# A change to a kernel

A Trainium2 kernel in Tile for eight cores. Each change is traced through the code before it is run; then its result is given, and at the end why.

## The reference

~~~python
import numpy as np
import jax
import jax.numpy as jnp
def _softmax(x, axis=-1):
    return jax.nn.softmax(x, axis=axis)
def _gelu(x):
    return jax.nn.gelu(x, approximate=True)
def _silu(x):
    return jax.nn.silu(x)
def _sigmoid(x):
    return jax.nn.sigmoid(x)
def _layernorm(x, axis=-1, eps=1e-05):
    m = jnp.mean(x, axis=axis, keepdims=True)
    v = jnp.var(x, axis=axis, keepdims=True)
    return (x - m) / jnp.sqrt(v + eps)
def _scatter_add(tgt, idx, src, axis=0):
    return tgt.at[idx].add(src)
def _segment_sum(src, seg, n):
    return jax.ops.segment_sum(src, seg, n)
kernel_name = 'mk_seq_preln_d1_jaxref_r8_57d99f'
def setup_float32(seed: int=0):
    np.random.seed(seed)
    _w = jnp.asarray
    def _L0_attn_setup():
        import jax, jax.numpy as jnp
        import numpy as np
        D = 128
        HEAD_DIM = 64
        NHEADS = D // HEAD_DIM
        def _attention(x, wq_w, wq_b, wk_w, wk_b, wv_w, wv_b, wo_w, wo_b):
            B, S, _ = x.shape
            q = x @ wq_w.T + wq_b
            k = x @ wk_w.T + wk_b
            v = x @ wv_w.T + wv_b
            q = q.reshape(B, S, NHEADS, HEAD_DIM).transpose(0, 2, 1, 3)
            k = k.reshape(B, S, NHEADS, HEAD_DIM).transpose(0, 2, 1, 3)
            v = v.reshape(B, S, NHEADS, HEAD_DIM).transpose(0, 2, 1, 3)
            scale = jnp.sqrt(jnp.asarray(HEAD_DIM, dtype=x.dtype))
            logits = jnp.einsum('bhik,bhjk->bhij', q, k) / scale
            A = jax.nn.softmax(logits, axis=-1)
            preout = jnp.einsum('bhij,bhjd->bhid', A, v)
            preout = preout.transpose(0, 2, 1, 3).reshape(B, S, D)
            return preout @ wo_w.T + wo_b
        key = jax.random.key(0)
        ks = jax.random.split(key, 9)
        B, S = (4, 256)
        scale = 1.0 / np.sqrt(D)
        inp = {'x': jax.random.normal(ks[0], (B, S, D), dtype=jnp.float32)}
        names = ['wq', 'wk', 'wv', 'wo']
        for i, n in enumerate(names):
            inp[n + '_w'] = jax.random.normal(ks[1 + 2 * i], (D, D), dtype=jnp.float32) * scale
            inp[n + '_b'] = jax.random.normal(ks[2 + 2 * i], (D,), dtype=jnp.float32) * scale
        return inp
    _L0_attn_in = _L0_attn_setup()
    def _L0_ffn_setup():
        import jax, jax.numpy as jnp
        import numpy as np
        BLOCK = 16
        _GRID = jnp.array([0.0, 0.5, 1.0, 1.5, 2.0, 3.0, 4.0, 6.0], dtype=jnp.float32)
        _MID = jnp.array([0.25, 0.75, 1.25, 1.75, 2.5, 3.5, 5.0], dtype=jnp.float32)
        def fp4_quant_dequant(x):
            shape = x.shape
            xb = x.reshape(shape[:-1] + (shape[-1] // BLOCK, BLOCK))
            scale = jnp.max(jnp.abs(xb), axis=-1, keepdims=True) / 6.0
            scale = jnp.maximum(scale, jnp.float32(1e-12))
            xn = xb / scale
            idx = jnp.searchsorted(_MID, jnp.abs(xn))
            q = _GRID[idx] * jnp.sign(xn) * scale
            return q.reshape(shape)
        def fp4_linear(x, w):
            xq = fp4_quant_dequant(x)
            wq = fp4_quant_dequant(w)
            return jnp.einsum('bsk,nk->bsn', xq, wq)
        key = jax.random.key(0)
        k1, k2, k3, k4 = jax.random.split(key, 4)
        H, I = (128, 352)
        x = jax.random.normal(k1, (4, 512, H), dtype=jnp.float32)
        w_gate = jax.random.normal(k2, (I, H), dtype=jnp.float32) * 0.02
        w_up = jax.random.normal(k3, (I, H), dtype=jnp.float32) * 0.02
        w_down = jax.random.normal(k4, (H, I), dtype=jnp.float32) * 0.02
        return {'x': x, 'w_gate': w_gate, 'w_up': w_up, 'w_down': w_down}
    _L0_ffn_in = _L0_ffn_setup()
    _d = {'L0_attn_x': _L0_attn_in['x'], 'L0_attn_wq_w': _L0_attn_in['wq_w'], 'L0_attn_wq_b': _L0_attn_in['wq_b'], 'L0_attn_wk_w': _L0_attn_in['wk_w'], 'L0_attn_wk_b': _L0_attn_in['wk_b'], 'L0_attn_wv_w': _L0_attn_in['wv_w'], 'L0_attn_wv_b': _L0_attn_in['wv_b'], 'L0_attn_wo_w': _L0_attn_in['wo_w'], 'L0_attn_wo_b': _L0_attn_in['wo_b'], 'L0_ffn_w_gate': _L0_ffn_in['w_gate'], 'L0_ffn_w_up': _L0_ffn_in['w_up'], 'L0_ffn_w_down': _L0_ffn_in['w_down']}
    _x0 = _d['L0_attn_x']
    _d['L0_attn_x'] = jax.random.normal(jax.random.fold_in(jax.random.key(0), 1), (16, 512, 128), dtype=_x0.dtype)
    del _x0
    return _d
def reference_float32(L0_attn_x, L0_attn_wq_w, L0_attn_wq_b, L0_attn_wk_w, L0_attn_wk_b, L0_attn_wv_w, L0_attn_wv_b, L0_attn_wo_w, L0_attn_wo_b, L0_ffn_w_gate, L0_ffn_w_up, L0_ffn_w_down):
    def _L0_attn_ref(x, wq_w, wq_b, wk_w, wk_b, wv_w, wv_b, wo_w, wo_b):
        import jax, jax.numpy as jnp
        import numpy as np
        D = 128
        HEAD_DIM = 64
        NHEADS = D // HEAD_DIM
        def _attention(x, wq_w, wq_b, wk_w, wk_b, wv_w, wv_b, wo_w, wo_b):
            B, S, _ = x.shape
            q = x @ wq_w.T + wq_b
            k = x @ wk_w.T + wk_b
            v = x @ wv_w.T + wv_b
            q = q.reshape(B, S, NHEADS, HEAD_DIM).transpose(0, 2, 1, 3)
            k = k.reshape(B, S, NHEADS, HEAD_DIM).transpose(0, 2, 1, 3)
            v = v.reshape(B, S, NHEADS, HEAD_DIM).transpose(0, 2, 1, 3)
            scale = jnp.sqrt(jnp.asarray(HEAD_DIM, dtype=x.dtype))
            logits = jnp.einsum('bhik,bhjk->bhij', q, k) / scale
            A = jax.nn.softmax(logits, axis=-1)
            preout = jnp.einsum('bhij,bhjd->bhid', A, v)
            preout = preout.transpose(0, 2, 1, 3).reshape(B, S, D)
            return preout @ wo_w.T + wo_b
        return _attention(x, wq_w, wq_b, wk_w, wk_b, wv_w, wv_b, wo_w, wo_b)
    def _L0_ffn_ref(x, w_gate, w_up, w_down):
        import jax, jax.numpy as jnp
        import numpy as np
        BLOCK = 16
        _GRID = jnp.array([0.0, 0.5, 1.0, 1.5, 2.0, 3.0, 4.0, 6.0], dtype=jnp.float32)
        _MID = jnp.array([0.25, 0.75, 1.25, 1.75, 2.5, 3.5, 5.0], dtype=jnp.float32)
        def fp4_quant_dequant(x):
            shape = x.shape
            xb = x.reshape(shape[:-1] + (shape[-1] // BLOCK, BLOCK))
            scale = jnp.max(jnp.abs(xb), axis=-1, keepdims=True) / 6.0
            scale = jnp.maximum(scale, jnp.float32(1e-12))
            xn = xb / scale
            idx = jnp.searchsorted(_MID, jnp.abs(xn))
            q = _GRID[idx] * jnp.sign(xn) * scale
            return q.reshape(shape)
        def fp4_linear(x, w):
            xq = fp4_quant_dequant(x)
            wq = fp4_quant_dequant(w)
            return jnp.einsum('bsk,nk->bsn', xq, wq)
        gate = fp4_linear(x, w_gate)
        y = fp4_linear(x, w_up)
        h = jax.nn.silu(gate) * y
        return fp4_linear(h, w_down)
    x = L0_attn_x
    x = x + _L0_attn_ref(_layernorm(x, axis=-1), L0_attn_wq_w, L0_attn_wq_b, L0_attn_wk_w, L0_attn_wk_b, L0_attn_wv_w, L0_attn_wv_b, L0_attn_wo_w, L0_attn_wo_b)
    x = x + _L0_ffn_ref(_layernorm(x, axis=-1), L0_ffn_w_gate, L0_ffn_w_up, L0_ffn_w_down)
    return x
_drawn_inputs = setup_float32
def setup_float32(seed=0):
    import zlib
    import numpy as np
    out = dict(_drawn_inputs(seed))
    spreads = {}
    factors = {'L0_attn_wq_b': 5.414,
     'L0_attn_wk_b': 8.0,
     'L0_ffn_w_gate': 5.815,
     'L0_ffn_w_up': 5.686,
     'L0_ffn_w_down': 5.723}
    for name, (base, spread) in spreads.items():
        noise = np.random.default_rng([zlib.crc32(name.encode()), seed]).standard_normal(out[name].shape)
        drawn = base * np.exp(spread * noise) if base else spread * noise
        out[name] = jnp.asarray(drawn.astype(out[name].dtype))
    for name, factor in factors.items():
        out[name] = (out[name] * factor).astype(out[name].dtype)
    return out
def setup_inputs():
    return {k: jnp.asarray(v).astype(jnp.bfloat16) for k, v in setup_float32(0).items()}
def reference(**inputs):
    out = reference_float32(**{k: v.astype(jnp.float32) for k, v in inputs.items()})
    return jax.tree.map(lambda v: v.astype(jnp.bfloat16), out)
~~~

## The kernel

This version passes the check below.

~~~python
import concourse.tile as tile
import concourse.bass as bass
from concourse import mybir
F32, F16, BF16 = mybir.dt.float32, mybir.dt.float16, mybir.dt.bfloat16
A = mybir.AluOpType
AF = mybir.ActivationFunctionType
AX = mybir.AxisListType
CORES = ("core_a", "core_b", "hbm")
ONE_DOWN = 1.0 - 2.0**-12
ONES16 = 0.007826805114746094
def input_shard_spec():
    return {
        "L0_attn_x": (CORES, None, None),
        "L0_ffn_w_gate": (CORES, None),
        "L0_ffn_w_up": (CORES, None),
        "L0_ffn_w_down": (("core_a", "core_b"), "hbm"),
    }
def kernel(tc, ins, outs):
    nc = tc.nc
    x_in = ins["L0_attn_x"]
    out = outs[0]
    V, S, G, T = nc.vector, nc.scalar, nc.gpsimd, nc.tensor
    from contextlib import ExitStack
    ctx = ExitStack()
    with ctx:
        cst = ctx.enter_context(tc.sbuf_pool(name="cst", bufs=1))
        wk = ctx.enter_context(tc.sbuf_pool(name="wk", bufs=3))
        ps = ctx.enter_context(tc.psum_pool(name="ps", bufs=2))
        ps1 = ctx.enter_context(tc.psum_pool(name="ps1", bufs=1))
        def pt(tag, shape, dt, name):
            return (ps1 if tag in ("m", "t") else ps).tile(shape, dt, name=name, tag=tag)
        x_sb = cst.tile([128, 2, 4, 128], BF16, name="x_sb")
        w_sb = {n: cst.tile([128, 128], BF16, name=n + "_sb") for n in ("wq", "wk", "wv", "wo")}
        bq = cst.tile([128, 1], BF16, name="bq")
        bk = cst.tile([128, 1], BF16, name="bk")
        bo = cst.tile([128, 1], BF16, name="bo")
        bv = cst.tile([128, 1], BF16, name="bv")
        wf = cst.tile([128, 176], BF16, name="wf")
        V.memset(wf[:], 0.0)
        def load_x(b, eng):
            eng.dma_start(out=x_sb[:, b], in_=x_in[b].rearrange("(p t) f -> p t f", t=4))
        def load_b(t, n, eng):
            with nc.allow_non_contiguous_dma(reason="small bias"):
                eng.dma_start(out=t[:], in_=ins[f"L0_attn_{n}_b"][:].rearrange("(d o) -> d o", o=1))
        load_x(0, nc.sync)
        load_x(1, nc.scalar)
        for n, e in (("wq", nc.sync), ("wk", nc.scalar), ("wv", nc.sync), ("wo", nc.scalar)):
            e.dma_start(out=w_sb[n][:], in_=ins[f"L0_attn_{n}_w"][:, :])
        load_b(bq, "wq", nc.sync)
        load_b(bk, "wk", nc.scalar)
        nc.sync.dma_start(out=wf[0:44, 0:128], in_=ins["L0_ffn_w_gate"][:, :])
        nc.scalar.dma_start(out=wf[44:88, 0:128], in_=ins["L0_ffn_w_up"][:, :])
        nc.sync.dma_start(out=wf[96:128, :], in_=ins["L0_ffn_w_down"][:, :])
        load_b(bv, "wv", nc.sync)
        load_b(bo, "wo", nc.sync)
        idb = cst.tile([128, 128], BF16, name="idb")
        idh = cst.tile([128, 128], F16, name="idh")
        cen = cst.tile([128, 128], BF16, name="cen")
        mhalf = cst.tile([128, 8], F32, name="mhalf")
        qT = cst.tile([128, 2, 2, 512], F16, name="qT")
        kT = cst.tile([128, 2, 2, 512], F16, name="kT")
        va = cst.tile([128, 2, 4, 2, 65], F16, name="va")
        mcz = cst.tile([128, 4, 4, 128], F16, name="mcz")
        hq = cst.tile([128, 8, 384], BF16, name="hq")
        wfq = cst.tile([128, 192], F16, name="wfq")
        def late_consts():
            G.memset(va[:, :, :, :, 64:65], 1.0)
            G.memset(wfq[:, 176:192], 0.0)
            G.memset(cen[:], -1.0 / 128)
            G.affine_select(out=cen[:], in_=cen[:], compare_op=A.not_equal, fill=127.0 / 128, base=0, pattern=[[-1, 128]], channel_multiplier=1)
            G.memset(hq[:].rearrange("p i (c j) -> p i c j", c=2)[:, :, :, 176:192], 0.0)
        bqs = cst.tile([128, 1], F32, name="bqs")
        bkf = cst.tile([128, 1], F32, name="bkf")
        bvf = cst.tile([128, 1], F32, name="bvf")
        bob = cst.tile([128, 128], BF16, name="bob")
        xn = cst.tile([128, 2, 4, 128], F16, name="xn")
        st = cst.tile([128, 8, 6], F32, name="st")
        mv = cst.tile([128, 8, 2], F32, name="mv")
        rs1 = cst.tile([128, 8], F32, name="rs1")
        def ln_stats(b):
            for t in range(4):
                i = b * 4 + t
                V.bn_stats(out=st[:, i, :], in_=x_sb[:, b, t, :])
            if b == 0:
                V.tensor_copy(out=idh[:], in_=idb[:])
            for t in range(4):
                i = b * 4 + t
                V.bn_aggr(out=mv[:, i, :], in_=st[:, i, :])
            sl = slice(b * 4, b * 4 + 4)
            V.tensor_scalar(out=rs1[:, sl], in0=mv[:, sl, 1], scalar1=1e-5, scalar2=None, op0=A.add)
            G.tensor_tensor(out=rs1[:, sl], in0=rs1[:, sl], in1=mhalf[:, sl], op=A.pow)
        def ln_norm(b):
            for t in range(4):
                i = b * 4 + t
                V.tensor_scalar(out=xn[:, b, t, :], in0=x_sb[:, b, t, :], scalar1=mv[:, i, 0:1], scalar2=rs1[:, i:i + 1],
                                op0=A.subtract, op1=A.mult)
        wT = {}
        def w_trans(n):
            p = pt("t", [128, 128], BF16, "p_wt")
            T.transpose(p[:], w_sb[n][:], idb[:])
            wT[n] = cst.tile([128, 128], BF16, name=n + "T")
            S.copy(out=wT[n][:], in_=p[:])
        xT = cst.tile([128, 2, 512], BF16, name="xT")
        xnT = cst.tile([128, 2, 512], F16, name="xnT")
        def x_trans(b):
            p = pt("t", [128, 4, 128], BF16, "p_xT")
            for t in range(4):
                T.transpose(p[:, t, :], x_sb[:, b, t, :], idb[:])
            V.tensor_copy(out=xT[:, b, :], in_=p[:].rearrange("p t f -> p (t f)"))
        def xn_trans(b):
            p = pt("m", [128, 4, 128], F16, "p_xnT")
            for t in range(4):
                T.transpose(p[:, t, :], xn[:, b, t, :], idh[:])
            V.tensor_copy(out=xnT[:, b, :], in_=p[:].rearrange("p t f -> p (t f)"))
        def qk(b):
            pq = pt("X", [128, 512], F32, "p_q")
            T.matmul(pq[:], lhsT=wT["wq"][:], rhs=xnT[:, b, :], start=True, stop=True)
            pk = pt("X", [128, 512], F32, "p_k")
            T.matmul(pk[:], lhsT=wT["wk"][:], rhs=xnT[:, b, :], start=True, stop=True)
            for h in range(2):
                hs = slice(h * 64, h * 64 + 64)
                if b == 0 and h == 0:
                    V.tensor_scalar(out=kT[0:64, b, h, :], in0=pk[hs, :], scalar1=bkf[hs, :], scalar2=None, op0=A.add)
                S.activation(out=qT[0:64, b, h, :], in_=pq[hs, :], func=AF.Identity, scale=0.125, bias=bqs[hs, :])
                if b == 1 or h == 1:
                    S.activation(out=kT[0:64, b, h, :], in_=pk[hs, :], func=AF.Identity, bias=bkf[hs, :])
        def vproj(b):
            pv = pt("o", [128, 4, 2, 64], F32, "p_v")
            for t in range(4):
                T.matmul(pv[:, t].rearrange("p h d -> p (h d)"), lhsT=xnT[:, b, t * 128:(t + 1) * 128], rhs=wT["wv"][:], start=True, stop=True)
            S.copy(out=va[:, b, :, :, 0:64], in_=pv[:])
        on = cst.tile([128, 2, 4, 128], F16, name="on")
        exs = {}
        state = {}
        def att_max(u, steps=range(4)):
            b, h = divmod(u, 2)
            for t in steps:
                pl = pt("L", [128, 512], F32, "pl")
                T.matmul(pl[:], lhsT=qT[:, b, h, t * 128:(t + 1) * 128], rhs=kT[:, b, h, :], start=True, stop=True)
                V.tensor_reduce(out=mcz[:, u, t, 64:65], in_=pl[:], axis=AX.X, op=A.max, negate=True)
        def att_row(u):
            b, h = divmod(u, 2)
            pr = pt("m", [128, 512], F16, "p_mr")
            for t in range(4):
                T.transpose(pr[:, t * 128:(t + 1) * 128], mcz[:, u, t, :], idh[:])
            V.tensor_copy(out=qT[64:65, b, h, :], in_=pr[64:65, :])
        def att_exp(u, steps=range(4)):
            b, h = divmod(u, 2)
            if u not in exs:
                exs[u] = wk.tile([128, 4, 512], F16, name="ex")
            ex = exs[u]
            for t in steps:
                pe = pt("X", [128, 512], F32, "pe")
                T.matmul(pe[:], lhsT=kT[:, b, h, t * 128:(t + 1) * 128], rhs=qT[:, b, h, :], start=True, stop=True)
                state["exp"] = S.activation(out=ex[:, t, :], in_=pe[:], func=AF.Exp)
        def att_out(u):
            b, h = divmod(u, 2)
            ex = exs[u]
            po = pt("o", [128, 4, 65], F32, "p_o")
            for t in range(4):
                for j in range(4):
                    T.matmul(po[:, t, :], lhsT=ex[:, j, t * 128:(t + 1) * 128], rhs=va[:, b, j, h, :], start=(j == 0), stop=(j == 3))
            ri = wk.tile([128, 4, 1], F32, name="ri")
            V.reciprocal(out=ri[:], in_=po[:, :, 64:65])
            V.tensor_tensor(out=on[:, b, :, h * 64:h * 64 + 64], in0=po[:, :, 0:64], in1=ri[:].broadcast_to([128, 4, 64]), op=A.mult)
        wr = cst.tile([128, 8, 184], F16, name="wr")
        wsend = cst.tile([128, 184], F16, name="wsend")
        wdC = cst.tile([128, 4, 32], F16, name="wdC")
        def quant_w():
            v = wf[:].rearrange("p (b k) -> p b k", k=16)
            am = wk.tile([128, 11, 1], F32, name="amw")
            V.tensor_reduce(out=am[:, :, 0], in_=v, axis=AX.X, op=A.max, apply_absolute_value=True)
            s = wk.tile([128, 11, 1], F32, name="sw")
            V.tensor_scalar(out=s[:], in0=am[:], scalar1=1.0 / 6, scalar2=1e-12, op0=A.mult, op1=A.max)
            iv = wk.tile([128, 11, 1], F32, name="ivw")
            V.reciprocal(out=iv[:], in_=s[:])
            xv = wk.tile([128, 176], F32, name="xvw")
            V.scalar_tensor_tensor(out=xv[:].rearrange("p (b k) -> p b k", k=16), in0=v, scalar=ONE_DOWN,
                                   in1=iv[:].broadcast_to([128, 11, 16]), op0=A.mult, op1=A.mult)
            fp4_round(xv[:], 176, s[:].broadcast_to([128, 11, 16]), wfq[:, 0:176].rearrange("p (b k) -> p b k", k=16), "w")
            p = pt("t", [128, 3, 128], F16, "p_w")
            T.transpose(p[:, 0, :], wfq[:, 0:128], idh[:])
            T.transpose(p[0:64, 1, :], wfq[:, 128:192], idh[:])
            T.transpose(p[64:128, 1, :], wfq[:, 0:64], idh[:])
            T.transpose(p[:, 2, :], wfq[:, 64:192], idh[:])
            V.tensor_copy(out=wsend[:, 0:88], in_=p[:, 0, 0:88])
            V.tensor_copy(out=wsend[:, 88:184].rearrange("p (a n) -> p a n", a=3), in_=p[:, :, 96:128])
        def send_w():
            with tc.collective(replica_groups=[list(range(8))], shared_outs=[wr[:]], sems=1) as cc:
                (recv,) = cc.sems
                inc = cc.remote_dma_broadcast_einops(wr[:], wsend[:], remote_sem=recv, repeat="R p f -> S p R f")
                cc.wait_inc(recv, 16, acquire=[wr[:]])
            G.tensor_copy(out=wdC[0:64], in_=wr[0:64, 0::2, 120:152])
            G.tensor_copy(out=wdC[64:128], in_=wr[64:128, 1::2, 120:152])
        def fp4_round(xnv, n, s_b, dst, tag):
            E = wk.tile([128, n], BF16, name="E" + tag)
            S.activation(out=E[:], in_=xnv, func=AF.Abs, scale=512.0)
            V.tensor_scalar(out=E[:], in0=E[:], scalar1=640.0, scalar2=None, op0=A.max)
            t = wk.tile([128, n], F16, name="t" + tag)
            V.tensor_tensor(out=t[:], in0=xnv, in1=E[:], op=A.add)
            q = wk.tile([128, n], BF16, name="q" + tag)
            V.tensor_tensor(out=q[:], in0=t[:], in1=E[:], op=A.subtract)
            G.tensor_tensor(out=dst, in0=q[:].rearrange("p (b k) -> p b k", k=16), in1=s_b, op=A.mult)
        onT = cst.tile([128, 2, 512], F16, name="onT")
        xqT = cst.tile([128, 2, 512], F16, name="xqT")
        woh = cst.tile([128, 128], F16, name="woh")
        wol = cst.tile([128, 128], F16, name="wol")
        y = cst.tile([128, 2, 4, 128], BF16, name="y")
        NOSYNC = mybir.DependencyInfo(mybir.DependencyClass.NoSync, mybir.DependencyReason.DATA)
        rs2s = {}
        def wo_center():
            p = pt("t", [128, 128], F32, "p_woc")
            T.matmul(p[:], lhsT=w_sb["wo"][:], rhs=cen[:], start=True, stop=True)
            S.copy(out=woh[:], in_=p[:])
            V.tensor_tensor(out=wol[:], in0=p[:], in1=woh[:], op=A.subtract)
        def ln2(b):
            p = pt("t", [128, 4, 128], F16, "p_onT")
            for t in range(4):
                T.transpose(p[:, t, :], on[:, b, t, :], idh[:])
            S.activation(out=onT[:, b, :], in_=p[:].rearrange("p t f -> p (t f)"), func=AF.Identity, bias=bvf[:])
            px = pt("o", [128, 4, 128], F32, "p_x1")
            for t in range(4):
                ts_ = slice(t * 128, (t + 1) * 128)
                T.matmul(px[:, t, :], lhsT=xT[:, b, ts_], rhs=cen[:], start=True, stop=False)
                T.matmul(px[:, t, :], lhsT=bob[:], rhs=cen[:], start=False, stop=False)
                T.matmul(px[:, t, :], lhsT=onT[:, b, ts_], rhs=wol[:], start=False, stop=False)
                T.matmul(px[:, t, :], lhsT=onT[:, b, ts_], rhs=woh[:], start=False, stop=True)
            xc = wk.tile([128, 4, 128], F32, name="xc")
            S.copy(out=xc[:], in_=px[:])
            ss = wk.tile([128, 4], F32, name="ss")
            junk = wk.tile([128, 128], F16, name="junk")
            for t in range(4):
                S.activation(out=junk[:], in_=px[:, t, :], func=AF.Square, accum_out=ss[:, t:t + 1])
            va2 = wk.tile([128, 4], F32, name="va2")
            G.tensor_scalar(out=va2[:], in0=ss[:], scalar1=1.0 / 128, scalar2=1e-5, op0=A.mult, op1=A.add)
            rs2 = wk.tile([128, 4], F32, name="rs2")
            rs2s[b] = rs2
            G.tensor_tensor(out=rs2[:], in0=va2[:], in1=mhalf[:, 0:4], op=A.pow)
            am = wk.tile([128, 4, 8], F32, name="amx")
            V.tensor_reduce(out=am[:], in_=xc[:].rearrange("p t (b k) -> p t b k", k=16), axis=AX.X, op=A.max, apply_absolute_value=True)
            sd = wk.tile([128, 4, 1], F32, name="sd")
            V.scalar_tensor_tensor(out=sd[:, :, 0], in0=va2[:], scalar=1e-12, in1=rs2[:], op0=A.mult, op1=A.mult)
            s = wk.tile([128, 4, 8], F32, name="sx")
            V.scalar_tensor_tensor(out=s[:], in0=am[:], scalar=1.0 / 6, in1=sd[:].broadcast_to([128, 4, 8]), op0=A.mult, op1=A.max)
            iv = wk.tile([128, 32, 1], F32, name="ivx")
            s32 = s[:].rearrange("p t (b o) -> p (t b) o", o=1)
            V.reciprocal(out=iv[:], in_=s32)
            xv = wk.tile([128, 512], F32, name="xvx")
            V.tensor_tensor(out=xv[:].rearrange("p (b k) -> p b k", k=16), in0=xc[:].rearrange("p t (b k) -> p (t b) k", k=16),
                            in1=iv[:].broadcast_to([128, 32, 16]), op=A.mult)
            xq = wk.tile([128, 4, 128], F16, name="xq")
            fp4_round(xv[:], 512, s32.broadcast_to([128, 32, 16]), xq[:].rearrange("p t (b k) -> p (t b) k", k=16), "x")
            p = pt("t", [128, 4, 128], F16, "p_xqT")
            for t in range(4):
                T.transpose(p[:, t, :], xq[:, t, :], idh[:])
            V.tensor_copy(out=xqT[:, b, :], in_=p[:].rearrange("p t f -> p (t f)"))
        def ffn_up(b, ts, xeng=G, qeng=G):
            n = len(ts)
            hh = wk.tile([128, 704], F32, name="hh")
            for u, t in enumerate(ts):
                lt = xqT[:, b, t * 128:(t + 1) * 128]
                pg = pt("L", [128, 352], F32, "pg")
                T.matmul(pg[:], lhsT=lt, rhs=wr[:, :, 0:44], start=True, stop=True)
                pu = pt("X", [128, 352], F32, "pu")
                T.matmul(pu[:], lhsT=lt, rhs=wr[:, :, 44:88], start=True, stop=True)
                sg = wk.tile([128, 352], F32, name="sg")
                si = S.activation(out=sg[:], in_=pg[:], func=AF.Silu, scale=rs2s[b][:, t:t + 1])
                tc.add_manual_dep(si.ins, state["exp"].ins.name, NOSYNC, reason="exp before silu")
                V.scalar_tensor_tensor(out=hh[:, u * 352:(u + 1) * 352], in0=pu[:], scalar=rs2s[b][:, t:t + 1], in1=sg[:], op0=A.mult, op1=A.mult)
            N = 352 * n
            hv = hh[:, 0:N].rearrange("p (b k) -> p b k", k=16)
            am = wk.tile([128, 44, 1], F32, name="amh")
            V.tensor_reduce(out=am[:, 0:22 * n, 0], in_=hv, axis=AX.X, op=A.max, apply_absolute_value=True)
            s = wk.tile([128, 44, 1], F32, name="sh")
            V.tensor_scalar(out=s[:, 0:22 * n], in0=am[:, 0:22 * n], scalar1=1.0 / 6, scalar2=1e-12, op0=A.mult, op1=A.max)
            iv = wk.tile([128, 44, 1], F32, name="ivh")
            V.reciprocal(out=iv[:, 0:22 * n], in_=s[:, 0:22 * n])
            xv = wk.tile([128, 704], F32, name="xvh")
            xeng.tensor_tensor(out=xv[:, 0:N].rearrange("p (b k) -> p b k", k=16), in0=hv, in1=iv[:, 0:22 * n].broadcast_to([128, 22 * n, 16]), op=A.mult)
            E = wk.tile([128, 704], BF16, name="Eh")
            S.activation(out=E[:, 0:N], in_=xv[:, 0:N], func=AF.Abs, scale=512.0)
            V.tensor_scalar(out=E[:, 0:N], in0=E[:, 0:N], scalar1=640.0, scalar2=None, op0=A.max)
            tt = wk.tile([128, 704], F16, name="th")
            V.tensor_tensor(out=tt[:, 0:N], in0=xv[:, 0:N], in1=E[:, 0:N], op=A.add)
            q = wk.tile([128, 704], BF16, name="qh")
            V.tensor_tensor(out=q[:, 0:N], in0=tt[:, 0:N], in1=E[:, 0:N], op=A.subtract)
            for u, t in enumerate(ts):
                qeng.tensor_tensor(out=hq[:, b * 4 + t].rearrange("p (c j) -> p c j", c=2)[:, :, 0:176].rearrange("p c (b k) -> p c b k", k=16),
                                in0=q[:, u * 352:(u + 1) * 352].rearrange("p (c b k) -> p c b k", c=2, k=16),
                                in1=s[:, u * 22:(u + 1) * 22, :].rearrange("p (c b) o -> p c b o", c=2).broadcast_to([128, 2, 11, 16]), op=A.mult)
        def ffn_down(b, ts):
            for t in ts:
                hrow = hq[:, b * 4 + t]
                ph = pt("mt"[t % 2], [128, 3, 128], BF16, "p_hT")
                for c in range(3):
                    T.transpose(ph[:, c, :], hrow[:, c * 128:(c + 1) * 128], idb[:])
                hT = wk.tile([128, 3, 128], BF16, name="hT")
                S.copy(out=hT[:], in_=ph[:])
                py = pt("o", [128, 128], F32, "p_y")
                T.matmul(py[:], lhsT=idb[:], rhs=x_sb[:, b, t, :], start=True, stop=False)
                T.matmul(py[:], lhsT=bob[:], rhs=idb[:], start=False, stop=False)
                T.matmul(py[:], lhsT=onT[:, b, t * 128:(t + 1) * 128], rhs=wT["wo"][:], start=False, stop=False)
                T.matmul(py[:], lhsT=hT[:, 0, :], rhs=wr[:, 0::2, 88:120], start=False, stop=False)
                T.matmul(py[:], lhsT=hT[:, 1, :], rhs=wdC[:].rearrange("p a n -> p (a n)"), start=False, stop=False)
                T.matmul(py[:], lhsT=hT[:, 2, :], rhs=wr[:, 1::2, 152:184], start=False, stop=True)
                S.copy(out=y[:, b, t, :], in_=py[:])
        E_ = mybir.EngineType
        with tc.manual_schedule(engines={E_.DVE, E_.Activation, E_.Pool, E_.PE}):
            V.memset(mhalf[:], -0.5)
            V.memset(qT[64:128].rearrange("p a b f -> p (a b f)").bitcast(F32), 0.0)
            G.memset(idb[:], 0.0)
            G.memset(kT[64:128].rearrange("p a b f -> p (a b f)").bitcast(F32), 0.0)
            G.affine_select(out=idb[:], in_=idb[:], compare_op=A.not_equal, fill=1.0, base=0, pattern=[[-1, 128]], channel_multiplier=1)
            V.memset(mcz[:].rearrange("p a b f -> p (a b f)").bitcast(F32), 0.0)
            G.memset(kT[64:65].rearrange("p a b f -> p (a b f)").bitcast(F32), ONES16)
            ln_stats(0)
            w_trans("wq")
            w_trans("wk")
            ln_stats(1)
            ln_norm(0)
            xn_trans(0)
            V.tensor_scalar(out=bqs[:], in0=bq[:], scalar1=0.125, scalar2=None, op0=A.mult)
            V.tensor_copy(out=bkf[:], in_=bk[:])
            qk(0)
            ln_norm(1)
            w_trans("wv")
            att_max(0, (0, 1))
            xn_trans(1)
            att_max(0, (2, 3))
            qk(1)
            late_consts()
            vproj(0)
            att_max(1, (0,))
            att_row(0)
            att_max(1, (1,))
            att_exp(0, (0,))
            att_max(1, (2,))
            att_exp(0, (1,))
            quant_w()
            att_exp(0, (2,))
            att_max(1, (3,))
            att_exp(0, (3,))
            x_trans(0)
            w_trans("wo")
            att_max(2, (0,))
            att_row(1)
            send_w()
            att_exp(1, (0,))
            att_max(2, (1,))
            att_exp(1, (1,))
            V.tensor_copy(out=bvf[:], in_=bv[:])
            V.tensor_copy(out=bob[:], in_=bo[:].broadcast_to([128, 128]))
            att_out(0)
            att_exp(1, (2,))
            wo_center()
            att_max(2, (2,))
            att_exp(1, (3,))
            att_max(2, (3,))
        att_out(1)
        ln2(0)
        att_row(2)
        att_exp(2)
        vproj(1)
        x_trans(1)
        att_max(3)
        att_row(3)
        att_exp(3)
        att_out(2)
        att_out(3)
        pieces = [(0, (0, 1)), (0, (2, 3)), (1, (0, 1)), (1, (2, 3))]
        ya = [cst.tile([128, 8, 128 * len(ts)], BF16, name=f"ya{i}") for i, (b, ts) in enumerate(pieces)]
        with tc.collective(replica_groups=[list(range(8))], shared_outs=[t[:] for t in ya], sems=len(pieces)) as cc:
            recvs = cc.sems
            def gather(i):
                b, ts = pieces[i]
                cc.remote_dma_broadcast_einops(ya[i][:], y[:, b, ts[0]:ts[-1] + 1, :].rearrange("p t f -> p (t f)"), remote_sem=recvs[i], repeat="R p f -> S p R f")
            ffn_up(0, (0, 1))
            ln2(1)
            ffn_up(0, (2, 3))
            ffn_down(0, (0, 1))
            gather(0)
            ffn_up(1, (0, 1))
            ffn_down(0, (2, 3))
            gather(1)
            ffn_up(1, (2,), V, V)
            ffn_down(1, (0, 1))
            gather(2)
            ffn_up(1, (3,), V, V)
            ffn_down(1, (2,))
            ffn_down(1, (3,))
            gather(3)
            for i, (b, ts) in enumerate(pieces):
                cc.wait_inc(recvs[i], 16, acquire=[ya[i][:]])
        ov = out[:, :, :].rearrange("(r b) (p t) f -> b p r t f", b=2, t=4)
        for i, (b, ts) in enumerate(pieces):
            nc.sync.dma_start(out=ov[b][:, :, ts[0]:ts[-1] + 1, :].rearrange("p r t f -> p r (t f)"), in_=ya[i][:])
~~~

## The check

Each version is built for the chip and then run in the instruction-level simulator with its race detector on. The run must end, and the outputs must be finite and agree with the reference within bounds. A version can fail by a data race, a semaphore race, a deadlock, NaN or inf, wrong values, a read of memory that it has not written, or a refusal by the build. The simulator fills memory that was never written with NaN and refuses most reads of bytes that still belong to an earlier tile. Tile gives a tile its slot at its first write; tiles of one tag take their slots in the order in which the code first writes them, while other ready work may be reordered; a deadlock over slots is found when the kernel is built.

## Change 1, to the kernel above

~~~diff
--- before.py
+++ after.py
@@ -166,7 +166,8 @@
         wr = cst.tile([128, 8, 184], F16, name="wr")
         wsend = cst.tile([128, 184], F16, name="wsend")
         wdC = cst.tile([128, 4, 32], F16, name="wdC")
-        def quant_w():
+        qw = {}
+        def quant_w1():
             v = wf[:].rearrange("p (b k) -> p b k", k=16)
             am = wk.tile([128, 11, 1], F32, name="amw")
             V.tensor_reduce(out=am[:, :, 0], in_=v, axis=AX.X, op=A.max, apply_absolute_value=True)
@@ -177,7 +178,13 @@
             xv = wk.tile([128, 176], F32, name="xvw")
             V.scalar_tensor_tensor(out=xv[:].rearrange("p (b k) -> p b k", k=16), in0=v, scalar=ONE_DOWN,
                                    in1=iv[:].broadcast_to([128, 11, 16]), op0=A.mult, op1=A.mult)
-            fp4_round(xv[:], 176, s[:].broadcast_to([128, 11, 16]), wfq[:, 0:176].rearrange("p (b k) -> p b k", k=16), "w")
+            qw["s"], qw["xv"] = s, xv
+        def quant_w2():
+            qw["E"] = fp4_scale(qw["xv"][:], 176, "w")
+        def quant_w3():
+            fp4_finish(qw["xv"][:], qw["E"], 176, qw["s"][:].broadcast_to([128, 11, 16]),
+                       wfq[:, 0:176].rearrange("p (b k) -> p b k", k=16), "w", G)
+        def quant_w4():
             p = pt("t", [128, 3, 128], F16, "p_w")
             T.transpose(p[:, 0, :], wfq[:, 0:128], idh[:])
             T.transpose(p[0:64, 1, :], wfq[:, 128:192], idh[:])
@@ -192,15 +199,17 @@
                 cc.wait_inc(recv, 16, acquire=[wr[:]])
             G.tensor_copy(out=wdC[0:64], in_=wr[0:64, 0::2, 120:152])
             G.tensor_copy(out=wdC[64:128], in_=wr[64:128, 1::2, 120:152])
-        def fp4_round(xnv, n, s_b, dst, tag):
+        def fp4_scale(xnv, n, tag):
             E = wk.tile([128, n], BF16, name="E" + tag)
             S.activation(out=E[:], in_=xnv, func=AF.Abs, scale=512.0)
+            return E
+        def fp4_finish(xnv, E, n, s_b, dst, tag, eng):
             V.tensor_scalar(out=E[:], in0=E[:], scalar1=640.0, scalar2=None, op0=A.max)
             t = wk.tile([128, n], F16, name="t" + tag)
             V.tensor_tensor(out=t[:], in0=xnv, in1=E[:], op=A.add)
             q = wk.tile([128, n], BF16, name="q" + tag)
             V.tensor_tensor(out=q[:], in0=t[:], in1=E[:], op=A.subtract)
-            G.tensor_tensor(out=dst, in0=q[:].rearrange("p (b k) -> p b k", k=16), in1=s_b, op=A.mult)
+            eng.tensor_tensor(out=dst, in0=q[:].rearrange("p (b k) -> p b k", k=16), in1=s_b, op=A.mult)
         onT = cst.tile([128, 2, 512], F16, name="onT")
         xqT = cst.tile([128, 2, 512], F16, name="xqT")
         woh = cst.tile([128, 128], F16, name="woh")
@@ -249,7 +258,7 @@
             V.tensor_tensor(out=xv[:].rearrange("p (b k) -> p b k", k=16), in0=xc[:].rearrange("p t (b k) -> p (t b) k", k=16),
                             in1=iv[:].broadcast_to([128, 32, 16]), op=A.mult)
             xq = wk.tile([128, 4, 128], F16, name="xq")
-            fp4_round(xv[:], 512, s32.broadcast_to([128, 32, 16]), xq[:].rearrange("p t (b k) -> p (t b) k", k=16), "x")
+            fp4_finish(xv[:], fp4_scale(xv[:], 512, "x"), 512, s32.broadcast_to([128, 32, 16]), xq[:].rearrange("p t (b k) -> p (t b) k", k=16), "x", G)
             p = pt("t", [128, 4, 128], F16, "p_xqT")
             for t in range(4):
                 T.transpose(p[:, t, :], xq[:, t, :], idh[:])
@@ -321,48 +330,46 @@
             xn_trans(0)
             V.tensor_scalar(out=bqs[:], in0=bq[:], scalar1=0.125, scalar2=None, op0=A.mult)
             V.tensor_copy(out=bkf[:], in_=bk[:])
+            quant_w1()
             qk(0)
+            quant_w2()
+            w_trans("wv")
             ln_norm(1)
-            w_trans("wv")
+            quant_w3()
             att_max(0, (0, 1))
             xn_trans(1)
             att_max(0, (2, 3))
             qk(1)
+            quant_w4()
             late_consts()
+            att_max(1, (0, 1))
+            att_row(0)
             vproj(0)
-            att_max(1, (0,))
-            att_row(0)
-            att_max(1, (1,))
+            att_max(1, (2,))
             att_exp(0, (0,))
-            att_max(1, (2,))
-            att_exp(0, (1,))
-            quant_w()
-            att_exp(0, (2,))
             att_max(1, (3,))
-            att_exp(0, (3,))
+            att_exp(0, (1, 2, 3))
+            send_w()
             x_trans(0)
             w_trans("wo")
-            att_max(2, (0,))
-            att_row(1)
-            send_w()
-            att_exp(1, (0,))
-            att_max(2, (1,))
-            att_exp(1, (1,))
             V.tensor_copy(out=bvf[:], in_=bv[:])
             V.tensor_copy(out=bob[:], in_=bo[:].broadcast_to([128, 128]))
-            att_out(0)
-            att_exp(1, (2,))
+            att_max(2, (0, 1))
+            att_row(1)
             wo_center()
             att_max(2, (2,))
-            att_exp(1, (3,))
+            att_exp(1, (0,))
             att_max(2, (3,))
-        att_out(1)
+            att_exp(1, (1, 2, 3))
+            att_out(0)
+            att_max(3, (0, 1))
+            att_out(1)
         ln2(0)
         att_row(2)
+        att_max(3, (2, 3))
         att_exp(2)
         vproj(1)
         x_trans(1)
-        att_max(3)
         att_row(3)
         att_exp(3)
         att_out(2)
~~~

### Trace

1. The diff, hunk by hunk.
- Hunk 1 replaces `quant_w` with `quant_w1` to `quant_w4` plus a dict `qw`; it touches wk tags `amw`, `sw`, `ivw`, `xvw`.
- Hunk 2 makes `quant_w2` call `fp4_scale` (ScalarE, tag `Ew`), `quant_w3` call `fp4_finish` (VectorE, then Pool, into `wfq[:, 0:176]`), and `quant_w4` do the transposes (PSUM tag `t`) and the `wsend` copies.
- Hunk 3 splits `fp4_round` into `fp4_scale` and `fp4_finish`, with an engine parameter.
- Hunk 4 rewrites the call in `ln2` to the two new functions, engine `G`.
- Hunk 5 reorders the hand schedule: the quant pieces move early, `quant_w4()` stands in front of `late_consts()`, `vproj(0)` follows `att_row(0)`, and `send_w` comes earlier. `att_max(2..3)`, `att_exp(1)`, `att_out(0)` and `att_out(1)` move, and part of `att_max(3)` moves into the block.

2. Are the split names bound before use? `quant_w1` sets `qw["s"], qw["xv"] = s, xv`; `quant_w2` sets `qw["E"]`; `quant_w3` reads all three. The calls run 1, 2, 3, 4. `fp4_scale` and `fp4_finish` are defined later in the text but before the schedule calls them. `E` is passed as a tile and indexed as `E[:]`. In `ln2` the inner `fp4_scale` call is evaluated first, so ScalarE writes `Ex` before VectorE updates it. The names are sound.

3. Do the operands stay legal? The final multiply still runs on `G` with `q`, `s_b` and `dst` all in SBUF, so Pool never meets PSUM. The arithmetic is the old one, piece for piece. The tiles `sw`, `xvw`, `Ew` each have one instance in three slots, so holding them longer takes no slot from anyone.

4. Who writes each column of `wfq` before `quant_w4` reads it? The tile is `[128, 192]` F16 in the bufs=1 pool. There are two writers. `quant_w3` writes `wfq[:, 0:176]`. The other is `G.memset(wfq[:, 176:192], 0.0)`, inside `late_consts`.
- The readers in `quant_w4` are `T.transpose(p[:, 0, :], wfq[:, 0:128], idh[:])` (columns 0 to 127, written), `T.transpose(p[0:64, 1, :], wfq[:, 128:192], idh[:])` (columns 128 to 191), `T.transpose(p[64:128, 1, :], wfq[:, 0:64], ...)` (written), and `T.transpose(p[:, 2, :], wfq[:, 64:192], ...)` (columns 64 to 191).
- So the second and fourth read columns 176 to 191 of all 128 partitions.

5. Is the memset ordered ahead by anything? The old list had `late_consts()` right after `qk(1)`, well before `quant_w()`. The new list reads `qk(1)`, `quant_w4()`, `late_consts()`. Dependencies follow the order in which the code issues accesses, so the memset now comes after the read: a write-after-read, with the memset made to wait for the transposes. The block is `tc.manual_schedule` over DVE, Activation, Pool and PE, and the printed program order is the hand order. No other line of the kernel writes columns 176 to 191 earlier; `V.memset(wf[:], 0.0)` fills `wf`, a different tile of width 176. The two transposes therefore read 16 columns never written.

6. What follows from the read? The simulator has NaN in those bytes. A transpose sends input column c to output row c, so `p[48:64, 1, :]` and `p[112:128, 2, :]` become NaN. `V.tensor_copy(out=wsend[:, 88:184]..., in_=p[:, :, 96:128])` carries them: `wsend` columns 120:152 on partitions 48 to 63, and columns 152:184 on partitions 112 to 127. `send_w` broadcasts this to `wr`, and `wdC[0:64]` takes the first part.
- In `ffn_down`, the matching `hT` rows are zeros from the `hq` memset. Zero times NaN is NaN, so `py` and `y` would be NaN. The zero padding of `hq` does not hide it.

7. Could the padding bytes hold an earlier tile's data instead? `wfq` is in `cst` with bufs=1 and its own name, so no earlier tile shares its slot there. The bytes are simply unwritten.

8. Does the new order deadlock elsewhere? `w_trans("wv")` uses tag `t`, freed by its `S.copy`, which sits behind the `quant_w2` activation; that waits on VectorE's `quant_w1`, issued before `qk(0)`'s VectorE work. `quant_w4` takes `t` after that copy, and its two VectorE copies free it for `x_trans(0)`. Among other engines' accesses to the tiles it writes, `late_consts` on Pool waits only for the PE reads. No cycle shows.

9. Are the moved attention steps fed? `vproj(0)` needs `wT["wv"]` and `xnT[:, 0]`, both written earlier. `att_max(3, (0, 1))` needs `qT` and `kT` of b=1, h=1 from `qk(1)`, and `att_row(3)` still follows both halves. `att_out(0)` reads the ones column of `va`, written in `late_consts`, and follows `att_exp(0)`. `wo_center` reads `cen`, also after `late_consts`. PSUM tags remain X, L, o twice each and m, t once: eight banks.

10. `send_w` reads the finished `wsend` and has an unchanged count of 16 with its own semaphore. Pool's two `wdC` copies wait on the receipt, and nothing that feeds the send is behind them on Pool.

11. Weighing: one fault, certain on every schedule. The transposes in `quant_w4` read `wfq[:, 176:192]` before `late_consts` writes it. NaN in the output would be the consequence, but the unwritten read comes first. The forecast is failure by a read of never-written memory.

Verdict before the run: it reads memory that it has not written, or goes out of bounds (chance of passing: 3 in 100).

### Result

The version produced NaN or inf.

~~~text
concourse.bass_interp.WorkerFailure: Worker process crashed during simulation: 1 (exit code 1), 2 (exit code 1), 3 (exit code 1), 4 (exit code 1), 5 (exit code 1), 6 (exit code 1), 7 (exit code 1), 8 (exit code 1)
Worker 1 raised bass_rust.NonfiniteError: p_w_269 has 1024 nan elements, 8.333333333333332%
(The other workers' errors are in this exception's `raised`, and on stderr.)
~~~

## Trying a fix

Steps 4 to 6 hold. The `[:, :, 96:128]` copy of `p_w` reads 128 x 3 x 32 = 12288 elements, 8.33% of which are the 1024 NaN: 16 partitions x 32, twice. The padding memset has to precede `quant_w4`; `quant_w1` keeps the new order.

~~~diff
--- before.py
+++ after.py
@@ -66,5 +66,4 @@
         def late_consts():
             G.memset(va[:, :, :, :, 64:65], 1.0)
-            G.memset(wfq[:, 176:192], 0.0)
             G.memset(cen[:], -1.0 / 128)
             G.affine_select(out=cen[:], in_=cen[:], compare_op=A.not_equal, fill=127.0 / 128, base=0, pattern=[[-1, 128]], channel_multiplier=1)
@@ -169,4 +168,5 @@
         qw = {}
         def quant_w1():
+            G.memset(wfq[:, 176:192], 0.0)
             v = wf[:].rearrange("p (b k) -> p b k", k=16)
             am = wk.tile([128, 11, 1], F32, name="amw")
~~~

Columns 176 to 191 are zeroed before the transposes read them, and `quant_w3` fills columns 0 to 175, so `p_w` is finite. The memset waits for nothing and takes no new tile or slot. `cen`, the ones of `va` and the padding of `hq` still precede their readers. What remains is a fault that the NaN hid in the reordered attention steps or the earlier `send_w`; the slot order traced shows none. Chance of passing: 93 in 100.

The patched version passed the check.

The run confirms that zeroing the padding inside `quant_w1` cures the read for the check, with the change's order kept; the patched version was not run on a chip. "The memset waits for nothing" is too strong: it has no data to wait for, but in Pool's hand order it stands behind `ln_stats(1)`'s `G.tensor_tensor`, which waits for VectorE. The patch gives up no part of the change, and the printed code shows no second place to mend.

## Why change 1 failed

The deciding rule, that the simulator fills memory that was never written with NaN, comes from the statement of the check. Before the change, `late_consts()` stood ahead of `quant_w()`, so the padding was zeroed before the transposes.

The matching rows of `hT` are zeros from the `hq` memset, so on a chip finite leftover bytes would add zero; bytes that spell NaN or infinity would not. No harm on a chip is shown, and none was run.

The trace in hindsight. Step 5 decided it, with the column ranges of step 4 and the rows of step 6. The cause was right, but step 11's "failure by a read of never-written memory" names the wrong report: the simulator let the transposes read, and raised `NonfiniteError` on `p_w`. Its "NaN in the output" was not reached, since the run stopped at `p_w`, before `wsend` was sent. Step 1 credits hunk 1 with `quant_w2` to `quant_w4`, which hunk 2 defines; nothing turns on it. The patched version bears out steps 8 to 10 for the check: the new order, the moved attention steps and the earlier `send_w` built and ran.

To carry over. When reads of a tile are moved ahead of code that writes part of it, such as a helper that holds constant memsets, list each column the moved reads cover, padding included, and find the line that writes it earlier in program order.
